# A change to a kernel

A Trainium2 kernel in raw Bass. Each change is traced through the code before it is run; then its result is given, and at the end why.

## The inputs

From the reference program:

~~~python
kernel_name = 'mk_recurrent_d2_jaxref_r8_b607f4'
~~~

The reference program's inputs, by name, type and shape:

~~~text
L0_attn_x: float32 [8, 512, 128]
L0_attn_w_qkv: float32 [128, 384]
L0_attn_b_qkv: float32 [384]
L0_attn_w_proj: float32 [128, 128]
L0_attn_b_proj: float32 [128]
L0_ffn_router_w: float32 [128, 8]
L0_ffn_w1: float32 [8, 128, 352]
L0_ffn_v1: float32 [8, 128, 352]
L0_ffn_w2: float32 [8, 352, 128]
L0_ffn_bias: float32 [128]
L1_attn_Wq: float32 [128, 128]
L1_attn_Wk: float32 [128, 128]
L1_attn_Wv: float32 [128, 128]
L1_attn_Wc: float32 [128, 128]
L1_attn_Ltri: float32 [16, 8, 8]
L1_ffn_Wr: float32 [128, 8]
L1_ffn_br: float32 [8]
L1_ffn_Wi: float32 [8, 128, 512]
L1_ffn_bi: float32 [8, 512]
L1_ffn_Wg: float32 [8, 128, 512]
L1_ffn_bg: float32 [8, 512]
L1_ffn_Wo: float32 [8, 512, 128]
L1_ffn_bo: float32 [8, 128]
L1_ffn_gamma: float32 [8, 128]
L1_ffn_beta: float32 [8, 128]
~~~

## The kernel

This version passes the check below. Parts that the changes do not touch are left out, as marked.

~~~python
from contextlib import ExitStack
import concourse.bass as bass
from concourse import mybir
F32 = mybir.dt.float32
F32R = mybir.dt.float32r
BF16 = mybir.dt.bfloat16
I32 = mybir.dt.int32
U32 = mybir.dt.uint32
ALU = mybir.AluOpType
ACT = mybir.ActivationFunctionType
AX = mybir.AxisListType.X
P = 128
EXPERTS = 8
SEQS = 8
SEQ = 512
QT = SEQ // P
TOK_TILES = SEQS * QT
# ... lines 18 to 20 left out
TILE = 512
TILES = 24
CHOICES = 2 * TOK_TILES
EPS_LN = 1e-5
EPS_EXPERT = 1e-12
def build(nc, x, w_qkv, b_qkv, w_proj, b_proj, router_w, w1, v1, w2, ffn_bias,
          Wq, Wk, Wv, Wc, Ltri, Wr, br, Wi, bi, Wg, bg, Wo, bo, gamma, beta, out):
    D = x.shape[2]
    F0 = w1.shape[2]
    F1 = Wi.shape[2]
# ... lines 31 to 38 stand in the diff
            return ctx.enter_context(nc.sbuf_tensor(name, shape, dt))
        def sem(name):
            return ctx.enter_context(nc.semaphore(name))
        ps = ctx.enter_context(nc.psum_tensor("ps", [P, 8, 512], F32))
# ... lines 43 to 49 stand in the diff
        ident = sb("ident", [P, P])
        before = sb("before", [P, P], BF16)
# ... lines 52 to 61 left out
        half = sb("half", [P, TOK_TILES])
        LOQ, LOK, BQ, BK, BV, NROWS = 0, 1, 2, 6, 10, 11
        rows = sb("rows", [1, NROWS, P])
# ... lines 65 to 75 left out
        wv_hi = sb("wv_hi", [P, D], F32R)
# ... lines 77 to 82 stand in the diff
        w3_lo = sb("w3_lo", [P, 3, D], F32R)
        ltri = sb("ltri", [P, HD])
        ldiag = sb("ldiag", [P, HEADS, HD])
        ldiagT = sb("ldiagT", [P, P])
        bdiag = sb("bdiag", [P, P])
# ... lines 88 to 90 left out
        stats = sb("stats", [P, TOK_TILES, 6])
        mv = sb("mv", [P, TOK_TILES, 2])
        veps = sb("veps", [P, TOK_TILES])
        rstd = sb("rstd", [P, TOK_TILES])
# ... lines 95 to 108 left out
        first = sb("first", [P, EXPERTS])
# ... lines 110 to 112 left out
        pos = sb("pos", [P, CHOICES], U32)
# ... lines 114 to 117 left out
        rden = sb("rden", [P, QT, 4])
# ... lines 119 to 124 stand in the diff
        emean = sb("emean", [P, 4])
        everstd = sb("everstd", [P, 2, 4])
        def stage():
            space = ExitStack()
            count = [0]
            def take(*shape, dt=F32):
                count[0] += 1
                return space.enter_context(nc.sbuf_tensor(f"stage{len(stages)}_{count[0]}", [P, *shape], dt)
                                           )[tuple([slice(None)] * (1 + len(shape)))]
            stages.append(space)
# ... lines 135 to 141 stand in the diff
        Qs = take_r(GROUPS, SEQ)
        Ks = take_r(2, SEQ)
# ... lines 144 to 154 left out
        take, take_r = stage()
# ... lines 156 to 164 left out
        take, take_r = stage()
        wu_hi = take_r(2, 2 * F1)
        wu_lo = take_r(2, 2 * F1)
        gT_hi = take_r(2, TILE)
# ... lines 169 to 175 stand in the diff
        ysb = take(2, 4, D)
# ... lines 177 to 183 stand in the diff
        ld_x = sem("ld_x")
        ld_x_again = sem("ld_x_again")
        ld_a = sem("ld_a")
        ld_b = sem("ld_b")
        zero_set = sem("zero_set")
        slots_zero = sem("slots_zero")
# ... lines 190 to 193 left out
        pe_setup = sem("pe_setup")
        setup_ev = sem("setup_ev")
        setup_done = sem("setup_done")
        two = lambda name: [sem(f"{name}{L}") for L in range(2)]
        veps_set, rstd_set, xn_set = two("veps_set"), two("rstd_set"), two("xn_set")
        tp_done, xhi_set, xlo_set = two("tp_done"), two("xhi_set"), two("xlo_set")
# ... lines 200 to 205 stand in the diff
        vec_in = [sem(f"vec_in{r}") for r in range(2)]
        w_hi_set, w_lo_set = two("w_hi_set"), two("w_lo_set")
        gT_mm, ghi_set, glo_set = two("gT_mm"), two("ghi_set"), two("glo_set")
# ... lines 209 to 217 stand in the diff
        stored = sem("stored")
        proj_mm, hi_set, lo_set, stack_set = (
            sem("proj_mm"), sem("hi_set"), sem("lo_set"), sem("stack_set"))
# ... lines 221 to 235 left out
        def spread(ap, axis, shape):
            return ap.unsqueeze(axis).to_broadcast(shape)
# ... lines 238 to 268 left out
        N_A, N_B = 8, 7
# ... lines 270 to 272 left out
        def _(sp):
# ... lines 274 to 284 left out
            sp.dma_start(ltri[:, :], Ltri.rearrange("h e f -> (h e) f")).then_inc(ld_b, 16)
# ... lines 286 to 295 stand in the diff
                for row, src in ((24, m_hi), (25, m_lo)):
# ... lines 297 to 310 left out
            def expert_loads(L):
# ... lines 312 to 314 left out
                def expert_of(i):
                    return sp.value_load(eid[0:1, bass.ds(i, 1)], min_val=0, max_val=EXPERTS - 1)
                def load_up(i, r, e=None):
                    e = expert_of(i) if e is None else e
                    for n, w in enumerate((gate, up)):
                        sp.dma_start(wraw[:, r, n * F:(n + 1) * F],
# ... lines 321 to 327 stand in the diff
                    wd = down[bass.ds(e, 1), :, :].rearrange("a f n -> (a f) n")
# ... lines 329 to 345 left out
                for i in range(2):
# ... lines 347 to 349 left out
                    if L == 1:
# ... lines 351 to 379 stand in the diff
                refill(TILES - 4, 0)
                refill(TILES - 3, 1, up=False)
                sp.wait_ge(down_mm[L], (TILES - 2) * nch)
# ... lines 383 to 395 stand in the diff
                        sp.wait_ge(qkv_mm, m + 1)
# ... lines 397 to 400 left out
            sp.wait_ge(pos_set[1], 2)
# ... lines 402 to 416 stand in the diff
            fill(before64[:, :], 1.0)
            fill(ones64[:, :], 1.0)
# ... lines 419 to 443 left out
            def outer(m):
                pool.wait_ge(qkv_set, m + 1)
                if m >= 2:
                    pool.wait_ge(kv_lo_set, m - 1)
                four = [P, HEADS, HD, HD]
                by_head = qkv[:, m % 4, :, :].rearrange("p n (h r) -> p n h r", r=HD)
# ... lines 450 to 469 stand in the diff
                def low_weights(i, r):
                    pool.wait_ge(w_hi_set[L], i + 1)
                    pool.tensor_tensor(wu_lo[:, r, 0:NW], wraw[:, r, 0:NW],
                                       wu_hi[:, r, 0:NW].bitcast(F32), ALU.subtract).then_inc(w_lo_set[L], 1)
# ... lines 474 to 536 stand in the diff
            pe.wait_ge(rows_set, 1)
            for n in range(NROWS):
                mm = pe.matmul(ps[:, 7, n:n + 1], rows[0:1, n, :], one_row[0:1, 0:1], start=True, stop=True)
# ... lines 540 to 542 left out
            for n in range(4):
                pe.transpose(ps[:, 5, n * P:(n + 1) * P], w4[:, n, :], ident[:, :])
# ... lines 545 to 574 stand in the diff
                router(SEQS - 1)
            def routing(L):
                pe.wait_ge(hot_set[L], 1)
                for e in range(EXPERTS):
                    mm = pe.matmul(ps[0:CHOICES, 3, e:e + 1],
# ... lines 580 to 685 left out
            def experts(L):
# ... lines 687 to 689 left out
                def turn(i, r, k):
                    pe.wait_ge(xg_in[L][r], (k + 1) * 16)
                    if not (isinstance(i, int) and i == 0):
# ... lines 693 to 699 stand in the diff
                    at, M = CH[L][f]
# ... lines 701 to 710 left out
                def down(i, r, f, k, fresh=False):
                    n, par = i * nch + f, (r * nch + f) % 2
                    M = CH[L][f][1]
# ... lines 714 to 723 left out
                def tile(i, r, k, fresh=False, more=True):
                    for f in range(nch):
                        if f < last:
                            up(i, r, f + 1, fresh=fresh and r == 0 and f + 1 < 2)
                        elif more:
                            up(i + 1, 1 - r, 0)
                        if f == 0 and more:
                            turn(i + 1, 1 - r, k + r)
                        down(i, r, f, k, fresh=fresh)
# ... lines 733 to 742 left out
            def chunk(m, s, k, now):
# ... lines 744 to 770 left out
                if now(-1):
# ... lines 772 to 775 left out
                    if now(-2):
# ... lines 777 to 782 stand in the diff
            pe.wait_ge(w_stack_set, 1)
            steps(pe, attend)
            pe.wait_ge(attn_set, SEQS + 1)
# ... lines 786 to 791 left out
            pe.wait_ge(attn1_set, TOK_TILES)
            experts(1)
# ... lines 794 to 803 stand in the diff
# ... lines 804 to 836 left out
            def experts(L):
                nch = len(CH[L])
                def high_rows(i, r):
                    act.wait_ge(gT_mm[L], i + 1)
# ... lines 841 to 855 stand in the diff
                        if L == 1 and f == 0:
                            act.wait_ge(dn_in[L][r], (k + 1) * 16 * NDN[L])
                        if not (first and r == 0 and f < 2):
                            act.wait_ge(h_set[L], n - 1)
                        act.wait_ge(gate_mm[L], n + 1)
                        if L == 0:
                            act.activation(gact[0:M, par, :], ps[0:M, 1 + 2 * par, :], ACT.Gelu).then_inc(act_set[L], 1)
                        else:
                            act.activation(gact[:, par, :], ps[:, 1 + 2 * par, :], ACT.Gelu,
                                           bias=ebcol[:, r, f:f + 1]).then_inc(gelu_set, 1)
# ... lines 866 to 879 stand in the diff
                with act.Fori(1, TILES // 2 - 1) as k:
# ... lines 881 to 884 left out
# ... lines 885 to 891 stand in the diff
                    act.activation(kv_hi[:, (s + 1) % 4, :], kv[:, (s + 1) % 2, :, :, :].rearrange("p h e d -> p (h e d)"),
                                   copy_f).then_inc(kv_hi_set, 1)
# ... lines 894 to 899 left out
                if now(-2):
# ... lines 901 to 903 left out
                    act.activation(attn[:, t, :] if isinstance(t, int) else
                                   attn[:, bass.ds(t, 1), :].rearrange("p a d -> p (a d)"),
                                   ps[:, 7, 0:P], copy_f).then_inc(attn1_set, 1)
# ... lines 907 to 930 stand in the diff
            def link(ins):
                ins.then_inc(dve_chain, 1)
                links[0] += 1
                dve.wait_ge(dve_chain, links[0])
            def split(hi, lo, src):
# ... lines 936 to 942 stand in the diff
                jrow = rows[0:1, :, :].rearrange("a n (j r) -> a n j r", j=4)
# ... lines 944 to 952 left out
                dve.tensor_copy(rows[0:1, BV, :], bqkv_row[0:1, 2 * D:3 * D]).then_inc(rows_set, 1)
                split(ws_hi[:, :, :, :].rearrange("p w g m -> p (w g m)"),
# ... lines 955 to 960 stand in the diff
                    lo_col = cols[:, LOQ + which:LOQ + which + 1]
                    at = (BQ, BK)[which]
# ... lines 963 to 975 left out
                dve.wait_ge(pe_setup, 3)
# ... lines 977 to 1007 stand in the diff
# ... lines 1008 to 1108 left out
            def experts(L):
                NW = 2 * (F0, F1)[L]
                nch = len(CH[L])
                def high_weights(i, r, k):
                    dve.wait_ge(up_in[L][r], (k + 1) * 32)
                    dve.tensor_copy(wu_hi[:, r, 0:NW], wraw[:, r, 0:NW]).then_inc(w_hi_set[L], 1)
# ... lines 1115 to 1128 stand in the diff
                        dve.bn_stats(estats[:, q, :], ysb[:, r, q, :]).then_inc(est_chain, 1)
                    even, odd = estats[:, :, 0:3], estats[:, :, 3:6]
                    dve.wait_ge(est_chain, i * 10 + 4)
# ... lines 1132 to 1137 left out
                    dve.tensor_scalar(eagg[:, 4, :], eagg[:, 2, :], 1.0 / D, EPS_EXPERT, ALU.mult, ALU.add
                                      ).then_inc(est_chain, 1)
                    dve.wait_ge(est_chain, i * 10 + 10)
                    dve.scalar_tensor_tensor(everstd[:, r, :], eagg[:, 3, :], 0.25, eagg[:, 4, :],
# ... lines 1142 to 1151 stand in the diff
                        dve.wait_ge(act_set[L], n + 1)
                        if not (first and r == 0 and f < 2):
                            dve.wait_ge(down_mm[L], n - 1)
                        if L == 0:
                            dve.wait_ge(up_mm[L], n + 1)
                            dve.tensor_tensor(hT[0:M, par, :], ps[0:M, 2 + 2 * par, :], gact[0:M, par, :],
                                              ALU.mult).then_inc(h_set[L], 1)
                        else:
                            dve.scalar_tensor_tensor(hT[:, par, :], gsig[:, par, :], 1.0, gact[:, par, :],
                                                     ALU.add, ALU.mult).then_inc(h_set[L], 1)
                        if f == 0 and not last:
                            high_weights(i + 1, 1 - r, k + r)
# ... lines 1164 to 1170 stand in the diff
                low_rows(0, 0)
# ... lines 1172 to 1176 left out
                k = TILES // 2 - 1
# ... lines 1178 to 1184 stand in the diff
                    r = (s + 1) % 4
# ... lines 1186 to 1202 left out
            def combine(L):
                if L == 0:
# ... lines 1205 to 1219 stand in the diff
                        ins = dve.tensor_tensor(zg[:, r, :, :], zg[:, r, :, :],
                                                spread(fbias_bc[:, :], 1, [P, QT, D]), ALU.add)
                    ins.then_inc(z_ready[L], 1)
                def add(b):
                    r = b % 2
                    dve.wait_ge(silu_set[L], b + 1)
# ... lines 1226 to 1244 stand in the diff
                ins = dve.tensor_copy(Km[g], spread(zero_col[:, :], 2, [P, 4, SEQ]))
            ins.then_inc(km_zero, 1)
            link(dve.memset(vaug[:, :, :, HD:HD + 1], 1.0))
            dve.sem_inc(attn_set, 1)
            dve.sem_inc(w_stack_set, 1)
# ... lines 1250 to 1256 stand in the diff
            combine(1)
# ... lines 1258 to 1276 left out
~~~

## The check

Each version is built for the chip and then run in the instruction-level simulator with its race detector on. The run must end, and the outputs must be finite and agree with the reference within bounds. A version can fail by a data race, a semaphore race, a deadlock, NaN or inf, wrong values, a read of memory that it has not written, or a refusal by the build. The simulator fills memory that was never written with NaN and refuses most reads of bytes that still belong to an earlier tile.

## Change 1, to the kernel above

~~~diff
--- before.py
+++ after.py
@@ -31,8 +31,10 @@
     SCALE = float(HD) ** -0.5
     CH = [[(0, 128), (128, 128), (256, F0 - 256)], [(c * 128, 128) for c in range(F1 // 128)]]
     FMAX = F1
-    slots_x = nc.dram_tensor("slots_x", [TILES * TILE, D], F32, kind="Internal").ap()
-    slots_y = nc.dram_tensor("slots_y", [TILES * TILE, D], F32, kind="Internal").ap()
+    DX = D + 1
+    slots_x = [nc.dram_tensor(f"slots_x{L}", [TILES * TILE, DX], F32, kind="Internal").ap() for L in range(2)]
+    TOKENS, TOKEN_ROW = SEQS * SEQ, TILES * TILE
+    token_y = nc.dram_tensor("token_y", [TOKEN_ROW + 2 * TOKENS, D], F32, kind="Internal").ap()
     ctx = ExitStack()
     with ctx:
         def sb(name, shape, dt=F32):
@@ -43,7 +45,7 @@
         with nc.sbuf_tensor("Km01", [P, 2, 4, SEQ], F32R) as Km01:
             pass
         xres = sb("xres", [P, TOK_TILES, D])
-        xn = sb("xn", [P, TOK_TILES, D])
+        xn = sb("xn", [P, TOK_TILES, DX])
         attn = sb("attn", [P, TOK_TILES, D])
         xT_hi = sb("xT_hi", [P, SEQS, SEQ], F32R)
         xT_lo = sb("xT_lo", [P, SEQS, SEQ], F32R)
@@ -77,6 +79,8 @@
         wv_lo = sb("wv_lo", [P, D], F32R)
         wproj = sb("wproj", [P, D])
         wrout = sb("wrout", [P, 2, EXPERTS])
+        wr_hi = sb("wr_hi", [P, 2, EXPERTS], F32R)
+        wr_lo = sb("wr_lo", [P, 2, EXPERTS], F32R)
         w4 = sb("w4", [P, 4, D])
         w4T = sb("w4T", [P, 4, D])
         w3_hi = sb("w3_hi", [P, 3, D], F32R)
@@ -119,6 +123,8 @@
         nmax = sb("nmax", [P, 2, 16])
         m_hi = sb("m_hi", [16, 2, P], F32R)
         m_lo = sb("m_lo", [16, 2, P], F32R)
+        ids = sb("ids", [P, TILES, 4], U32)
+        ids_now = sb("ids_now", [P, 2, 4], U32)
         ebcol = sb("ebcol", [P, 2, 8])
         estats = sb("estats", [P, 4, 6])
         eagg = sb("eagg", [P, 5, 4])
@@ -135,7 +141,8 @@
             return take, lambda *shape: take(*shape, dt=F32R)
         stages = []
         take, take_r = stage()
-        zeros = take(4096)
+        NZ = TILES * TILE // P
+        zeros = take(NZ, DX)
         wstack = take(2, GROUPS * 4, 32)
         stages[-1].close()
         take, take_r = stage()
@@ -169,7 +176,8 @@
         gT_lo = take_r(2, TILE)
         wraw = take(2, 2 * F1)
         wdn = take(2, 4, D)
-        xg = take(2, 4, D)
+        xg = take(2, 4, DX)
+        xb = take(2, 4, D)
         gact = take(2, TILE)
         gsig = take(2, TILE)
         hT = take(2, TILE)
@@ -177,7 +185,7 @@
         vecs = take(2, 3, D)
         stages[-1].close()
         take, take_r = stage()
-        yg = take(2, QT * 2, D)
+        yg = take(2, 2, QT, D)
         zg = take(2, QT, D)
         sg = take(2, QT, D)
         stages[-1].close()
@@ -200,6 +208,7 @@
         logit_mm, z_set, e_set = two("logit_mm"), two("z_set"), two("e_set")
         hot_set, tot_mm, carry_set = two("hot_set"), two("tot_mm"), two("carry_set")
         pos_mm, pos_set, scattered = two("pos_mm"), two("pos_set"), two("scattered")
+        row_set, ids_set, ids_now_set = two("row_set"), two("ids_set"), two("ids_now_set")
         up_in = [[sem(f"up_in{L}{r}") for r in range(2)] for L in range(2)]
         xg_in = [[sem(f"xg_in{L}{r}") for r in range(2)] for L in range(2)]
         dn_in = [[sem(f"dn_in{L}{r}") for r in range(2)] for L in range(2)]
@@ -209,9 +218,9 @@
         gate_mm, up_mm, act_set = two("gate_mm"), two("up_mm"), two("act_set")
         h_set, down_mm, y_read = two("h_set"), two("down_mm"), two("y_read")
         xb_set, y_set = sem("xb_set"), two("y_set")
-        est_chain, evar_set, erstd_set, xhat_set, gam_set = (
-            sem("est_chain"), sem("evar_set"), sem("erstd_set"), sem("xhat_set"), sem("gam_set"))
-        y_stored = [[sem(f"y_stored{L}{r}") for r in range(2)] for L in range(2)]
+        est_chain, evar_set, erstd_set, xhat_set = (
+            sem("est_chain"), sem("evar_set"), sem("erstd_set"), sem("xhat_set"))
+        rows_go, y_stored = two("rows_go"), two("y_stored")
         gelu_set, w_stack_set = sem("gelu_set"), sem("w_stack_set")
         gathered = [[sem(f"gathered{L}{r}") for r in range(2)] for L in range(2)]
         z_ready, silu_set, x_set = two("z_ready"), two("silu_set"), two("x_set")
@@ -286,10 +295,9 @@
             nb = 4 * EXPERTS
             sp.dma_start(ebias_rows[0:nb, :], bi.rearrange("e (c p) -> (e c) p", p=P)).then_inc(ld_b, 16)
             sp.dma_start(ebias_rows[nb:2 * nb, :], bg.rearrange("e (c p) -> (e c) p", p=P)).then_inc(ld_b, 16)
-            sp.wait_ge(zero_set, 1)
-            fill = slots_x.rearrange("(p a) d -> p (a d)", p=P)
-            for n in range(3):
-                sp.dma_start(fill[:, n * 4096:(n + 1) * 4096], zeros).then_inc(slots_zero, 16)
+            sp.wait_ge(zero_set, 4)
+            for L in range(2):
+                sp.dma_start(slots_x[L].rearrange("(p a) d -> p a d", p=P), zeros).then_inc(slots_zero, 16)
             def max_rows(u, r, g):
                 sp.wait_ge(mhi_set, u + 1)
                 sp.wait_ge(mlo_set, u + 1)
@@ -321,7 +329,7 @@
                                      w[bass.ds(e, 1), :, :].rearrange("a p n -> (a p) n")).then_inc(up_in[L][r], 16)
                 def load_x(i, r):
                     sp.dma_start(xg[:, r, :, :].rearrange("p k d -> p (k d)"),
-                                 slots_x[bass.ds(i * TILE, TILE), :].rearrange("(p k) d -> p (k d)", p=P)
+                                 slots_x[L][bass.ds(i * TILE, TILE), :].rearrange("(p k) d -> p (k d)", p=P)
                                  ).then_inc(xg_in[L][r], 16)
                 def load_down(i, r, e=None):
                     e = expert_of(i) if e is None else e
@@ -351,29 +359,26 @@
                         load_vecs(i, i)
                 sp.wait_ge(w_lo_set[L], 1)
                 load_up(2, 0)
-                def store_y(i, r):
-                    sp.wait_ge(y_set[1], i + 1)
-                    sp.dma_start(slots_y[bass.ds(i * TILE, TILE), :].rearrange("(p k) d -> p (k d)", p=P),
-                                 ysb[:, r, :, :].rearrange("p q d -> p (q d)")).then_inc(y_stored[1][r], 16)
-                def refill(i, r, down=True, up=True, turn_over=True):
-                    e0 = expert_of(i) if L == 1 and turn_over else None
+                def refill(i, r, down=True, up=True, later=True):
+                    e0 = expert_of(i) if L == 1 and later else None
                     e1 = expert_of(i + 1) if down else None
                     e3 = expert_of(i + 3) if up else None
                     if down:
                         sp.wait_ge(down_mm[L], i * nch)
                         load_down(i + 1, 1 - r, e1)
-                    if L == 1 and turn_over:
-                        store_y(i - 2, r)
+                    if L == 1 and later:
+                        sp.wait_ge(y_set[1], i - 1)
                         load_vecs(i, r, e0)
                     if up:
                         sp.wait_ge(w_lo_set[L], i + 2)
                         load_up(i + 3, 1 - r, e3)
                     sp.wait_ge(gT_mm[L], i + 1)
+                    sp.wait_ge(ids_set[L], i + 1)
                     if L == 1:
                         sp.wait_ge(xb_set, i + 1)
                     load_x(i + 2, r)
-                refill(0, 0, down=False, turn_over=False)
-                refill(1, 1, turn_over=False)
+                refill(0, 0, down=False, later=False)
+                refill(1, 1, later=False)
                 with sp.Fori(1, (TILES - 2) // 2 - 1) as k:
                     refill(k * 2, 0)
                     refill(k * 2 + 1, 1)
@@ -383,13 +388,28 @@
                 load_down(TILES - 1, 1)
                 if L == 1:
                     for i in (TILES - 2, TILES - 1):
-                        store_y(i - 2, i % 2)
+                        sp.wait_ge(y_set[1], i - 1)
                         load_vecs(i, i % 2)
-                    for i in (TILES - 2, TILES - 1):
-                        store_y(i, i % 2)
             sp.wait_ge(attn_set, SEQS + 1)
             sp.dma_start(xres[:, :, :], x.rearrange("s (t p) d -> p (s t) d", p=P)).then_inc(ld_x_again, 16)
+            def load_outputs(L):
+                sp.wait_ge(y_stored[L], 64 * TILES)
+                for b in range(SEQS):
+                    if b >= 2:
+                        sp.wait_ge(z_ready[L], b - 1)
+                    for n in range(2):
+                        at = TOKEN_ROW + n * TOKENS + b * SEQ
+                        sp.dma_start(yg[:, b % 2, n, :, :],
+                                     token_y[at:at + SEQ, :].rearrange("(t p) d -> p t d", p=P)
+                                     ).then_inc(gathered[L][b % 2], 16)
+                    if L == 1 and b >= 2:
+                        store_out(b - 2)
+            def store_out(b):
+                sp.wait_ge(x_set[1], b + 1)
+                sp.dma_start(out[b, :, :].rearrange("(t p) d -> p t d", p=P),
+                             xres[:, QT * b:QT * (b + 1), :]).then_inc(stored, 16)
             expert_loads(0)
+            load_outputs(0)
             def load_chunk(m, s, k, now):
                 if now(4):
                     if now(0):
@@ -402,15 +422,19 @@
             sp.wait_ge(xlo_set[1], SEQS)
             chunk_steps(sp, load_chunk)
             expert_loads(1)
-            for b in range(SEQS):
-                sp.wait_ge(x_set[1], b + 1)
-                sp.dma_start(out[b, :, :].rearrange("(t p) d -> p t d", p=P),
-                             xres[:, QT * b:QT * (b + 1), :]).then_inc(stored, 16)
+            load_outputs(1)
+            store_out(SEQS - 2)
+            store_out(SEQS - 1)
             sp.wait_ge(stored, 16 * SEQS)
         @block.gpsimd
         def _(pool):
             def fill(ap, value):
                 pool.memset(ap, value).then_inc(pool_mem, 1)
+            for n in (1, 2):
+                pool.memset(zeros[:, n * (NZ // 3):(n + 1) * (NZ // 3), :], 0.0).then_inc(zero_set, 1)
+            pool.wait_ge(zero_set, 3)
+            pool.iota(zeros[:, :, D:DX], [[1, NZ], [0, 1]], base=0, channel_multiplier=NZ,
+                      allow_small_or_imprecise_dtypes=True).then_inc(zero_set, 1)
             fill(ident[:, :], 0.0)
             fill(before[:, :], 1.0)
             fill(ones_b[:, :], 1.0)
@@ -450,20 +474,31 @@
                 pool.tensor_tensor(kv[:, m % 2, :, :, :], spread(by_head[:, 1, :, :], 2, four),
                                    spread(by_head[:, 2, :, :], 3, four), ALU.mult).then_inc(kv_set, 1)
             def norm_and_scatter(L):
-                pool.wait_ge(veps_set[L], 1)
-                pool.tensor_tensor(rstd[:, :], veps[:, :], half[:, :], ALU.pow).then_inc(rstd_set[L], 1)
-                pool.wait_ge(pos_set[L], 1)
+                for b in range(SEQS):
+                    t = slice(b * QT, (b + 1) * QT)
+                    pool.wait_ge(veps_set[L], b + 1)
+                    pool.tensor_tensor(rstd[:, t], veps[:, t], half[:, t], ALU.pow).then_inc(rstd_set[L], 1)
                 if L == 0:
-                    pool.wait_ge(slots_zero, 48)
-                if L == 1:
+                    pool.wait_ge(slots_zero, 32)
+                else:
                     for m in (0, 1):
                         outer(m)
-                for c in range(CHOICES):
-                    if L == 1 and c % 2 == 0 and c // 2 + 2 < TOK_TILES:
-                        outer(c // 2 + 2)
-                    pool.indirect_dma_start(
-                        out=slots_x, out_offset=bass.IndirectOffsetOnAxis(ap=pos[:, c:c + 1], axis=0),
-                        in_=xn[:, c // 2, :], in_offset=None).then_inc(scattered[L], 16)
+                for n in range(2):
+                    if n == 1:
+                        pool.wait_ge(scattered[L], 16 * TOK_TILES)
+                    pool.wait_ge(xn_set[L], SEQS)
+                    pool.iota(xn[:, :, D:DX], [[P, TOK_TILES], [0, 1]], base=TOKEN_ROW + n * TOKENS, channel_multiplier=1,
+                              allow_small_or_imprecise_dtypes=True).then_inc(row_set[L], 1)
+                    pool.wait_ge(row_set[L], n + 1)
+                    pool.wait_ge(pos_set[L], 1)
+                    for t in range(TOK_TILES):
+                        c = 2 * t + n
+                        m = (n * TOK_TILES + t) // 2 + 2
+                        if L == 1 and t % 2 == 0 and m < TOK_TILES:
+                            outer(m)
+                        pool.indirect_dma_start(
+                            out=slots_x[L], out_offset=bass.IndirectOffsetOnAxis(ap=pos[:, c:c + 1], axis=0),
+                            in_=xn[:, t, :], in_offset=None).then_inc(scattered[L], 16)
             def experts(L):
                 NW = 2 * (F0, F1)[L]
                 nch = len(CH[L])
@@ -474,63 +509,68 @@
                 def add_bias(i, r, k):
                     pool.wait_ge(vec_in[r], (k + 1) * 48)
                     pool.wait_ge(xg_in[L][r], (k + 1) * 16)
-                    pool.wait_ge(y_stored[L][r], (k + 1) * 16)
-                    pool.tensor_tensor(ysb[:, r, :, :], xg[:, r, :, :],
+                    if not (isinstance(i, int) and i < 2):
+                        pool.wait_ge(y_read[L], i - 1)
+                    pool.tensor_tensor(xb[:, r, :, :], xg[:, r, :, 0:D],
                                        spread(vecs[:, r, 0, :], 1, [P, 4, D]), ALU.add).then_inc(xb_set, 1)
-                def finish(i, r):
+                def root(i, r):
                     pool.wait_ge(evar_set, i + 1)
                     pool.tensor_tensor(everstd[:, r, :], everstd[:, r, :], half[:, 0:4], ALU.pow
                                        ).then_inc(erstd_set, 1)
-                    pool.wait_ge(xhat_set, i + 1)
-                    pool.tensor_tensor(ysb[:, r, :, :], ysb[:, r, :, :],
-                                       spread(vecs[:, r, 1, :], 1, [P, 4, D]), ALU.mult).then_inc(gam_set, 1)
-                    pool.wait_ge(gam_set, i + 1)
-                    pool.tensor_tensor(ysb[:, r, :, :], ysb[:, r, :, :],
-                                       spread(vecs[:, r, 2, :], 1, [P, 4, D]), ALU.add).then_inc(y_set[L], 1)
+                def rows_of_tile(i, r, stored):
+                    pool.wait_ge(ids_set[L], i + 1)
+                    if not (isinstance(i, int) and i < 2):
+                        pool.wait_ge(y_stored[L], stored * 64)
+                    pool.tensor_copy(ids_now[:, r, :], ids[:, i, :] if isinstance(i, int) else
+                                     ids[:, bass.ds(i, 1), :].rearrange("p a q -> p (a q)")).then_inc(ids_now_set[L], 1)
+                def scatter(i, r):
+                    pool.wait_ge(ids_now_set[L], i + 1)
+                    pool.wait_ge((y_read[0], y_set[1])[L], i + 1)
+                    pool.sem_inc(rows_go[L], 1)
+                    for q in range(4):
+                        pool.indirect_dma_start(
+                            out=token_y, out_offset=bass.IndirectOffsetOnAxis(ap=ids_now[:, r, q:q + 1], axis=0),
+                            in_=ysb[:, r, q, :], in_offset=None).then_inc(y_stored[L], 16)
                 low_weights(0, 0)
                 low_weights(1, 1)
                 if L == 0:
-                    with pool.Fori(1, TILES // 2) as k:
+                    def rows(i, r):
+                        rows_of_tile(i, r, i)
+                        scatter(i, r)
+                    low_weights(2, 0)
+                    rows(0, 0)
+                    with pool.Fori(1, TILES // 2 - 1) as k:
                         for r in range(2):
-                            low_weights(k * 2 + r, r)
+                            low_weights(k * 2 + r + 1, 1 - r)
+                            rows(k * 2 + r - 1, 1 - r)
+                    low_weights(TILES - 1, 1)
+                    for i in range(TILES - 3, TILES):
+                        rows(i, i % 2)
                     return
+                def tile(i, r, k, more=True):
+                    if more:
+                        low_weights(i + 1, 1 - r)
+                    rows_of_tile(i - 1, 1 - r, i - 2)
+                    add_bias(i, r, k)
+                    root(i - 1, 1 - r)
+                    if not (isinstance(i, int) and i < 2):
+                        scatter(i - 2, r)
                 add_bias(0, 0, 0)
-                low_weights(2, 0)
-                add_bias(1, 1, 0)
-                finish(0, 0)
-                with pool.Fori(1, TILES // 2 - 1) as k:
-                    low_weights(k * 2 + 1, 1)
-                    add_bias(k * 2, 0, k)
-                    finish(k * 2 - 1, 1)
-                    low_weights(k * 2 + 2, 0)
-                    add_bias(k * 2 + 1, 1, k)
-                    finish(k * 2, 0)
-                low_weights(TILES - 1, 1)
-                add_bias(TILES - 2, 0, TILES // 2 - 1)
-                finish(TILES - 3, 1)
-                add_bias(TILES - 1, 1, TILES // 2 - 1)
-                finish(TILES - 2, 0)
-                finish(TILES - 1, 1)
-            def gather(L):
-                for r in range(2):
-                    pool.wait_ge(y_stored[L][r], 16 * (TILES // 2 + 1))
-                pool.wait_ge(down_mm[L], TILES * len(CH[L]))
-                for b in range(SEQS):
-                    r = b % 2
-                    if b >= 2:
-                        pool.wait_ge(z_ready[L], b - 1)
-                    for n in range(2 * QT):
-                        c = 2 * QT * b + n
-                        pool.indirect_dma_start(
-                            out=yg[:, r, n, :], out_offset=None, in_=slots_y,
-                            in_offset=bass.IndirectOffsetOnAxis(ap=pos[:, c:c + 1], axis=0)
-                        ).then_inc(gathered[L][r], 16)
+                for i in range(1, 4):
+                    tile(i, i % 2, i // 2)
+                with pool.Fori(2, TILES // 2 - 1) as k:
+                    for r in range(2):
+                        tile(k * 2 + r, r, k)
+                tile(TILES - 2, 0, TILES // 2 - 1)
+                tile(TILES - 1, 1, TILES // 2 - 1, more=False)
+                rows_of_tile(TILES - 1, 1, TILES - 2)
+                root(TILES - 1, 1)
+                scatter(TILES - 2, 0)
+                scatter(TILES - 1, 1)
             norm_and_scatter(0)
             experts(0)
-            gather(0)
             norm_and_scatter(1)
             experts(1)
-            gather(1)
         @block.tensor
         def _(pe):
             pe.wait_ge(pool_mem, 9)
@@ -545,30 +585,30 @@
             nb = 8 * EXPERTS
             pe.transpose(ps[:, 3, 0:nb], ebias_rows[:, :], ident[0:nb, 0:nb])
             pe.transpose(ps[:, 4, 0:P], ldiag[:, :, :].rearrange("p h d -> p (h d)"), ident[:, :]).then_inc(pe_setup, 1)
-            pe.wait_ge(setup_ev, 1)
-            pe.matmul(ps[:, 4, P:2 * P], ldiagT[:, :], ldiagT[:, :], start=True, stop=True).then_inc(pe_setup, 1)
-            pe.wait_ge(setup_ev, 2)
-            pe.matmul(ps[:, 4, 2 * P:3 * P], bdiag[:, :], w4T[:, 3, :], start=True, stop=True).then_inc(pe_setup, 1)
+            def combine_weights():
+                pe.wait_ge(setup_ev, 1)
+                pe.matmul(ps[:, 4, P:2 * P], ldiagT[:, :], ldiagT[:, :], start=True, stop=True).then_inc(pe_setup, 1)
+                pe.wait_ge(setup_ev, 2)
+                pe.matmul(ps[:, 4, 2 * P:3 * P], bdiag[:, :], w4T[:, 3, :], start=True, stop=True
+                          ).then_inc(pe_setup, 1)
             def norm(L):
                 def router(b):
                     pe.wait_ge(xhi_set[L], b + 1)
                     pe.wait_ge(xlo_set[L], b + 1)
                     for t in range(QT):
                         at = (b * QT + t) * EXPERTS
-                        for n, half_x in enumerate((xT_hi, xT_lo)):
-                            mm = pe.matmul(ps[:, 2, at:at + EXPERTS],
-                                           half_x[:, b, t * P:(t + 1) * P].bitcast(F32), wrout[:, L, :],
-                                           start=(n == 0), stop=(n == 1))
+                        tok = slice(t * P, (t + 1) * P)
+                        for n, (half_x, half_w) in enumerate(((xT_hi, wr_hi), (xT_hi, wr_lo), (xT_lo, wr_hi))):
+                            mm = pe.matmul(ps[:, 2, at:at + EXPERTS], half_x[:, b, tok], half_w[:, L, :],
+                                           start=(n == 0), stop=(n == 2))
                     mm.then_inc(logit_mm[L], 1)
-                if L == 0:
-                    pe.wait_ge(ld_a, 16 * N_A)
                 for b in range(SEQS):
                     pe.wait_ge(xn_set[L], b + 1)
                     if b >= 2:
                         pe.wait_ge(xhi_set[L], b - 1)
                         pe.wait_ge(xlo_set[L], b - 1)
                     for t in range(QT):
-                        mm = pe.transpose(ps[:, b % 2, t * P:(t + 1) * P], xn[:, b * QT + t, :], ident[:, :])
+                        mm = pe.transpose(ps[:, b % 2, t * P:(t + 1) * P], xn[:, b * QT + t, 0:D], ident[:, :])
                     mm.then_inc(tp_done[L], 1)
                     if b >= 1:
                         router(b - 1)
@@ -693,7 +733,7 @@
                         pe.wait_ge(ghi_set[L], i)
                         pe.wait_ge(glo_set[L], i)
                     for q in range(4):
-                        mm = pe.transpose(ps[:, 0, q * P:(q + 1) * P], xg[:, r, q, :], ident[:, :])
+                        mm = pe.transpose(ps[:, 0, q * P:(q + 1) * P], xg[:, r, q, 0:D], ident[:, :])
                     mm.then_inc(gT_mm[L], 1)
                 def up(i, r, f, fresh=False):
                     n, par = i * nch + f, (r * nch + f) % 2
@@ -777,6 +817,7 @@
                         pe.wait_ge(y1T_set, m - 1)
                     pe.transpose(ps[:, 6, 0:P], y1[:, (s - 1) % 2, :], ident[:, :]).then_inc(y1T_mm, 1)
             norm(0)
+            combine_weights()
             routing(0)
             pe.wait_ge(setup_done, 1)
             pe.wait_ge(pos_set[0], 2)
@@ -794,10 +835,10 @@
         @block.scalar
         def _(act):
             ident_f, copy_f = ACT.Identity, ACT.Copy
-            def norm(L):
-                for b in range(SEQS):
-                    act.wait_ge(tp_done[L], b + 1)
-                    act.activation(xT_hi[:, b, :], ps[:, b % 2, :], copy_f).then_inc(xhi_set[L], 1)
+            def high_tokens(L, b):
+                act.wait_ge(tp_done[L], b + 1)
+                act.activation(xT_hi[:, b, :], ps[:, b % 2, :], copy_f).then_inc(xhi_set[L], 1)
+            def exponentials(L):
                 act.wait_ge(z_set[L], 1)
                 act.activation(elog[:, :, :], logits[:, :, :], ACT.Exp).then_inc(e_set[L], 1)
             def attend(u, g, b, now):
@@ -841,15 +882,9 @@
                     act.activation(gT_hi[:, r, :], ps[:, 0, :], copy_f).then_inc(ghi_set[L], 1)
                 def write_y(i, r, k):
                     act.wait_ge(down_mm[L], (i + 1) * nch)
-                    act.wait_ge(y_stored[L][r], (k + 1) * 16)
+                    act.wait_ge(ids_now_set[L], i + 1)
                     act.activation(ysb[:, r, :, :].rearrange("p q d -> p (q d)"), ps[:, 5 + r, :], copy_f
                                    ).then_inc(y_read[L], 1)
-                def store(i, r):
-                    if L == 1:
-                        return
-                    act.wait_ge(y_read[L], i + 1)
-                    act.dma_start(slots_y[bass.ds(i * TILE, TILE), :].rearrange("(p k) d -> p (k d)", p=P),
-                                  ysb[:, r, :, :].rearrange("p q d -> p (q d)")).then_inc(y_stored[L][r], 16)
                 def tile(i, r, k, first=False, last=False):
                     for f in range(nch):
                         n, par, M = i * nch + f, (r * nch + f) % 2, CH[L][f][1]
@@ -866,14 +901,10 @@
                             act.wait_ge(up_mm[L], n + 1)
                             act.activation(gsig[:, par, :], ps[:, 2 + 2 * par, :], ACT.Tanh, scale=0.5,
                                            bias=ebcol[:, r, 4 + f:5 + f]).then_inc(act_set[L], 1)
-                        if L == 0 and f == 0 and not (first and r == 0):
+                        if L == 0 and f == nch - 1 and not (first and r == 0):
                             write_y(i - 1, 1 - r, k - 1 + r)
                         if f == 1 and not last:
                             high_rows(i + 1, 1 - r)
-                        if f == nch - 1 and not (first and r == 0):
-                            store(i - 1, 1 - r)
-                for r in range(2):
-                    act.sem_inc(y_stored[L][r], 16)
                 high_rows(0, 0)
                 tile(0, 0, 0, first=True)
                 tile(1, 1, 0, first=True)
@@ -885,7 +916,6 @@
                 tile(k * 2 + 1, 1, k, last=True)
                 if L == 0:
                     write_y(TILES - 1, 1, k)
-                store(TILES - 1, 1)
             def chunk(m, s, k, now):
                 if now(1):
                     act.wait_ge(kv_set, m + 2)
@@ -907,24 +937,30 @@
                 if now(-1):
                     act.wait_ge(y1T_mm, m)
                     act.activation(y1T[:, (s - 1) % 2, :], ps[:, 6, 0:P], copy_f).then_inc(y1T_set, 1)
-            def gate(L):
-                for b in range(SEQS):
-                    r = b % 2
-                    act.wait_ge(z_ready[L], b + 1)
-                    if b >= 2:
-                        act.wait_ge(x_set[L], b - 1)
-                    act.activation(sg[:, r, :, :], zg[:, r, :, :], ACT.Silu).then_inc(silu_set[L], 1)
+            def gate(L, b):
+                r = b % 2
+                act.wait_ge(z_ready[L], b + 1)
+                if b >= 2:
+                    act.wait_ge(x_set[L], b - 1)
+                act.activation(sg[:, r, :, :], zg[:, r, :, :], ACT.Silu).then_inc(silu_set[L], 1)
+            for b in range(SEQS):
+                high_tokens(0, b)
+            exponentials(0)
             act.wait_ge(setup_done, 1)
-            norm(0)
-            act.wait_ge(slots_zero, 48)
+            act.wait_ge(slots_zero, 32)
             act.wait_ge(w_stack_set, 1)
             steps(act, attend)
             experts(0)
-            gate(0)
-            norm(1)
+            for b in range(SEQS + 2):
+                if b < SEQS:
+                    gate(0, b)
+                if b >= 2:
+                    high_tokens(1, b - 2)
+            exponentials(1)
             chunk_steps(act, chunk)
             experts(1)
-            gate(1)
+            for b in range(SEQS):
+                gate(1, b)
         @block.vector
         def _(dve):
             links = [0]
@@ -936,7 +972,6 @@
                 link(dve.tensor_copy(hi, src))
                 link(dve.tensor_tensor(lo, src, hi.bitcast(F32), ALU.subtract))
             def setup():
-                dve.memset(zeros, 0.0).then_inc(zero_set, 1)
                 link(dve.memset(rows[:, :, :], 0.0))
                 link(dve.memset(wstack, 0.0))
                 dve.wait_ge(ld_a, 16 * N_A)
@@ -955,6 +990,8 @@
                       ws_lo[:, :, :, :].rearrange("p w g m -> p (w g m)"),
                       wstack.rearrange("p w h r -> p (w h r)"))
                 split(wv_hi[:, :], wv_lo[:, :], wqkv[:, 2 * D:3 * D])
+                split(wr_hi[:, :, :], wr_lo[:, :, :], wrout[:, :, :])
+            def setup_end():
                 dve.wait_ge(pe_setup, 1)
                 link(dve.tensor_copy(cols[:, :], ps[:, 7, 0:NROWS]))
                 for which in range(2):
@@ -977,31 +1014,29 @@
                 dve.tensor_copy(bdiag[:, :], ps[:, 4, P:2 * P]).then_inc(setup_ev, 1)
                 dve.wait_ge(pe_setup, 4)
                 dve.tensor_copy(wcomb[:, :], ps[:, 4, 2 * P:3 * P]).then_inc(setup_done, 1)
-            def statistics(t):
-                link(dve.bn_stats(stats[:, t, :], xres[:, t, :]))
-                return dve.bn_aggr(mv[:, t, :], stats[:, t, :])
-            def norm(L):
-                if L == 0:
-                    dve.wait_ge(ld_x, 16)
-                    for t in range(TOK_TILES):
-                        link(statistics(t))
-                dve.tensor_scalar(veps[:, :], mv[:, :, 1], EPS_LN, None, ALU.add).then_inc(veps_set[L], 1)
-                dve.wait_ge(rstd_set[L], 1)
+            def statistics(L, b):
+                tiles = range(b * QT, (b + 1) * QT)
+                for t in tiles:
+                    ins = dve.bn_stats(stats[:, t, :], xres[:, t, :])
+                link(ins)
+                for t in tiles:
+                    ins = dve.bn_aggr(mv[:, t, :], stats[:, t, :])
+                link(ins)
+                t = slice(b * QT, (b + 1) * QT)
+                dve.tensor_scalar(veps[:, t], mv[:, t, 1], EPS_LN, None, ALU.add).then_inc(veps_set[L], 1)
+            def normed(L, b):
+                dve.wait_ge(rstd_set[L], b + 1)
                 if L == 1:
                     dve.wait_ge(scattered[0], 16 * CHOICES)
-                def low(b):
-                    dve.wait_ge(xhi_set[L], b + 1)
-                    dve.wait_ge(tp_done[L], b + 1)
-                    dve.tensor_tensor(xT_lo[:, b, :], ps[:, b % 2, :], xT_hi[:, b, :].bitcast(F32),
-                                      ALU.subtract).then_inc(xlo_set[L], 1)
-                for b in range(SEQS):
-                    for t in range(b * QT, (b + 1) * QT):
-                        ins = dve.tensor_scalar(xn[:, t, :], xres[:, t, :], mv[:, t, 0:1], rstd[:, t:t + 1],
-                                                ALU.subtract, ALU.mult)
-                    ins.then_inc(xn_set[L], 1)
-                    if b >= 1:
-                        low(b - 1)
-                low(SEQS - 1)
+                for t in range(b * QT, (b + 1) * QT):
+                    ins = dve.tensor_scalar(xn[:, t, 0:D], xres[:, t, :], mv[:, t, 0:1], rstd[:, t:t + 1],
+                                            ALU.subtract, ALU.mult)
+                ins.then_inc(xn_set[L], 1)
+            def low_tokens(L, b):
+                dve.wait_ge(xhi_set[L], b + 1)
+                dve.wait_ge(tp_done[L], b + 1)
+                dve.tensor_tensor(xT_lo[:, b, :], ps[:, b % 2, :], xT_hi[:, b, :].bitcast(F32),
+                                  ALU.subtract).then_inc(xlo_set[L], 1)
             def routing(L):
                 S3 = [P, TOK_TILES, EXPERTS]
                 dve.wait_ge(logit_mm[L], SEQS)
@@ -1115,14 +1150,17 @@
                 def low_rows(i, r):
                     dve.wait_ge(gT_mm[L], i + 1)
                     dve.wait_ge(ghi_set[L], i + 1)
+                    dve.tensor_copy(ids[:, i, :] if isinstance(i, int) else
+                                    ids[:, bass.ds(i, 1), :].rearrange("p a q -> p (a q)"),
+                                    xg[:, r, :, D]).then_inc(ids_set[L], 1)
                     dve.tensor_tensor(gT_lo[:, r, :], ps[:, 0, :], gT_hi[:, r, :].bitcast(F32),
                                       ALU.subtract).then_inc(glo_set[L], 1)
-                def finish(i, r):
+                def finish(i, r, k):
                     dve.wait_ge(down_mm[L], (i + 1) * nch)
                     dve.wait_ge(xb_set, i + 1)
-                    y = ysb[:, r, :, :]
-                    dve.scalar_tensor_tensor(y.rearrange("p q d -> p (q d)"), ps[:, 5 + r, :], 0.5,
-                                             y.rearrange("p q d -> p (q d)"), ALU.mult, ALU.add
+                    dve.wait_ge(ids_now_set[L], i + 1)
+                    dve.scalar_tensor_tensor(ysb[:, r, :, :].rearrange("p q d -> p (q d)"), ps[:, 5 + r, :], 0.5,
+                                             xb[:, r, :, :].rearrange("p q d -> p (q d)"), ALU.mult, ALU.add
                                              ).then_inc(y_read[L], 1)
                     dve.wait_ge(y_read[L], i + 1)
                     for q in range(4):
@@ -1142,10 +1180,16 @@
                                              ALU.mult, ALU.add).then_inc(evar_set, 1)
                 def normalize(i, r):
                     dve.wait_ge(erstd_set, i + 1)
+                    y = ysb[:, r, :, :]
                     for q in range(4):
-                        ins = dve.tensor_scalar(ysb[:, r, q, :], ysb[:, r, q, :], emean[:, q:q + 1],
-                                                everstd[:, r, q:q + 1], ALU.subtract, ALU.mult)
+                        ins = dve.scalar_tensor_tensor(y[:, q, :], y[:, q, :], emean[:, q:q + 1], vecs[:, r, 1, :],
+                                                       ALU.subtract, ALU.mult)
                     ins.then_inc(xhat_set, 1)
+                    dve.wait_ge(xhat_set, i + 1)
+                    for q in range(4):
+                        ins = dve.scalar_tensor_tensor(y[:, q, :], y[:, q, :], everstd[:, r, q:q + 1], vecs[:, r, 2, :],
+                                                       ALU.mult, ALU.add)
+                    ins.then_inc(y_set[L], 1)
                 def tile(i, r, k, first=False, last=False):
                     for f in range(nch):
                         n, par, M = i * nch + f, (r * nch + f) % 2, CH[L][f][1]
@@ -1164,7 +1208,7 @@
                         if f == 1 and not last:
                             low_rows(i + 1, 1 - r)
                         if L == 1 and f == 1 and not (first and r == 0):
-                            finish(i - 1, 1 - r)
+                            finish(i - 1, 1 - r, k - 1 + r)
                         if L == 1 and f == 2 and not (first and r == 0):
                             normalize(i - 1, 1 - r)
                 high_weights(0, 0, 0)
@@ -1178,7 +1222,7 @@
                 tile(k * 2, 0, k)
                 tile(k * 2 + 1, 1, k, last=True)
                 if L == 1:
-                    finish(TILES - 1, 1)
+                    finish(TILES - 1, 1, k)
                     normalize(TILES - 1, 1)
             def chunk(m, s, k, now):
                 if now(1):
@@ -1205,15 +1249,15 @@
                     dve.wait_ge(ld_x_again, 16)
                 def weigh(b):
                     r = b % 2
-                    dve.wait_ge(gathered[L][r], 16 * 2 * QT * (b // 2 + 1))
+                    dve.wait_ge(gathered[L][r], 16 * 2 * (b // 2 + 1))
                     if b >= 2:
                         dve.wait_ge(silu_set[L], b - 1)
                     for q in range(QT):
-                        ins = dve.tensor_scalar(zg[:, r, q, :], yg[:, r, 2 * q, :],
+                        ins = dve.tensor_scalar(zg[:, r, q, :], yg[:, r, 0, q, :],
                                                 wsel[:, b * QT + q, 0:1], None, ALU.mult)
                     link(ins)
                     for q in range(QT):
-                        ins = dve.scalar_tensor_tensor(zg[:, r, q, :], yg[:, r, 2 * q + 1, :],
+                        ins = dve.scalar_tensor_tensor(zg[:, r, q, :], yg[:, r, 1, q, :],
                                                        wsel[:, b * QT + q, 1:2], zg[:, r, q, :], ALU.mult, ALU.add)
                     if L == 0:
                         link(ins)
@@ -1226,19 +1270,32 @@
                     link(dve.tensor_tensor(sg[:, r, :, :], sg[:, r, :, :], rows_of(attn, b), ALU.mult))
                     ins = dve.tensor_tensor(rows_of(xres, b), rows_of(xres, b), sg[:, r, :, :], ALU.add)
                     ins.then_inc(x_set[L], 1)
-                    dve.wait_ge(x_set[L], b + 1)
+                for b in range(SEQS + 3):
+                    if b < SEQS:
+                        weigh(b)
+                    if 1 <= b <= SEQS:
+                        add(b - 1)
                     if L == 0:
-                        for t in range(b * QT, (b + 1) * QT):
-                            link(statistics(t))
-                for b in range(SEQS):
-                    weigh(b)
-                    if b >= 1:
-                        add(b - 1)
-                add(SEQS - 1)
+                        if 1 <= b <= SEQS:
+                            dve.wait_ge(x_set[L], b)
+                            statistics(1, b - 1)
+                        if 2 <= b <= SEQS + 1:
+                            normed(1, b - 2)
+                        if b >= 3:
+                            low_tokens(1, b - 3)
+            dve.memset(zeros[:, 0:NZ // 3, :], 0.0).then_inc(zero_set, 1)
+            dve.wait_ge(ld_x, 16)
+            for b in range(SEQS):
+                statistics(0, b)
             setup()
-            norm(0)
+            for b in range(SEQS + 1):
+                if b < SEQS:
+                    normed(0, b)
+                if b >= 1:
+                    low_tokens(0, b - 1)
+            setup_end()
             routing(0)
-            dve.wait_ge(slots_zero, 48)
+            dve.wait_ge(slots_zero, 32)
             link(dve.memset(vaug, 0.0))
             link(dve.memset(zero_col[:, :], 0.0))
             for g in range(GROUPS):
@@ -1250,7 +1307,6 @@
             steps(dve, attend)
             experts(0)
             combine(0)
-            norm(1)
             routing(1)
             chunk_steps(dve, chunk)
             experts(1)
~~~

### Trace

1. Hunks in order.
 - DRAM: `slots_x` becomes two tensors of DX = 129 columns; `slots_y` goes; `token_y` has 12288 + 8192 rows.
 - SBUF: `xn` gains a column; new `wr_hi`, `wr_lo`, `ids`, `ids_now`, `xb`; `zeros` is [96, 129]; `xg` gains a column; `yg` is reshaped.
 - Semaphores: `row_set`, `ids_set`, `ids_now_set`, `rows_go` are new; `y_stored` is one per layer; `gam_set` goes.
 - SP: new fill, no `store_y`, `load_outputs`, `store_out`.
 - GpSimd: zero fill and iota, per-sequence `rstd`, scatter by choice, `rows_of_tile`, `scatter`, new layer-1 tile order, no gather.
 - PE: `combine_weights` after `norm(0)`, router in three F32R products.
 - ACT: `write_y` moves and waits on `ids_now_set`; `gate` interleaves with `high_tokens`.
 - DVE: split setup, `statistics`/`normed`/`low_tokens`, `ids` copy, two-stage `normalize`, pipelined `combine`.

2. Zero fill. NZ = 12288/128 = 96. DVE clears 0:32, GpSimd 32:64 and 64:96, giving `zero_set` 3. `pool.wait_ge(zero_set, 3)` precedes the iota, the fourth increment, and SP waits for 4. No increment can stand in for another. Slot row p*96+a gets id p*96+a, matching `"(p a) d -> p a d"`. Two DMAs give 32, the new value in all three waits.

3. Does the larger `zeros` (49,536 B) meet an early write of a later stage? SP loads experts after `attn_set >= SEQS + 1`, which needs DVE's `sem_inc` after `slots_zero`; ACT waits `slots_zero, 32` before `attend`, GpSimd before its scatters. Closed. The SBUF total cannot be formed: many declarations are left out. The always-live growth is 128 + 128 + 416 B, and `xb` plus `xg` add 4,128 B to a shared stage.

4. Token ids. The iota gives 12288 + n*8192 + t*128 + p, below 2^24, so fp32 and the U32 casts are exact. `load_outputs` reads row 12288 + n*8192 + b*512 + t*128 + p into `yg[p, b%2, n, t]`. The column `pos[:, 2*t+n]` and weights `wsel[..., n]` agree. Empty slots carry their own slot row, below 12288, so they never overwrite a token row. The largest row is 20479, in bounds. Capacity: 16 full tiles plus at most 8 partial ones is 24.

5. Can the second iota overwrite `xn` under DMA? `pool.wait_ge(scattered[L], 16 * TOK_TILES)` is met only by all 32 DMAs issued by then. Layer 1's first iota follows `xn_set[1]`, and DVE's `normed(1, b)` waited `scattered[0], 16 * CHOICES`. The iota is read after `row_set`. Column D is not read by PE's `0:D`. Closed.

6. `outer` indexing in layer 1: n=0 gives m = 2..17, n=1 gives 18..31, with 0 and 1 before. All 32 once, ascending. They come after `xn_set` of layer 1, which does not need `outer`.

7. Layer 0 expert tail. `rows(0,0)` skips its wait. At Fori k=1: `low_weights(3,1)`, `rows(1,1)` waits `y_stored >= 64`; r=1: `low_weights(4,0)`, `rows(2,0)` waits 128. At k=10: `low_weights(22,0)`, `rows(20,0)`; then weight 23 and rows 21, 22, 23. Every wait equals all increments issued so far, so intermediate DMA counts cannot mislead. The Trainium skill's DMA page requires exactly this: only the full count means the data landed.

8. Does layer 0 cycle? ACT's `write_y(i-1)` at f=2 of tile i waits `ids_now_set >= i`. GpSimd sets it after `low_weights(i+1)`, which needs DVE `high_weights(i+1)` at f=0 of tile i, then `ids_set`, set in tile i-2, and the scatter of i-2, whose `y_read` came in ACT tile i-1. ACT's f=0 activation precedes all this. No cycle. `ysb[r]` is rewritten only after earlier scatters landed.

9. Layer 1 waits. `tile(3)`: `rows_of_tile(2, 0, 1)` waits 64; scatter(0) was issued in tile 2. Tile 10: row 9 waits 8*64, scatters 0..7 issued. Tile 23: row 22 waits 21*64, scatters 0..20 issued; then scatter(21), and row 23 waits 22*64. All exact. `ids_now[(i-1)%2]` was last read by scatter(i-3), covered by that count.

10. Layer 1 cycle check at tile i. DVE f=0 supplies `high_weights(i+1)`; GpSimd's `low_weights(i+1)` and `rows_of_tile(i-1)` follow; DVE f=1 `finish(i-1)` has `ids_now_set` i and `xb_set` i from GpSimd tile i-1. GpSimd `add_bias(i)` needs vectors i, which SP loads after `y_set >= i-1` (normalize(i-2), DVE tile i-1) and `down_mm` i*nch (PE tile i-1). `root(i-1)` then frees `normalize(i-1)` at f=2. The end works too: vectors 22 need `y_set` 21, vectors 23 need 22. No cycle.

11. Buffer reuse there. `xb[r]`: `add_bias(i)` waits `y_read >= i-1`, finish(i-2). `vecs[r]`: `y_set` follows the last read, in `normalize`. `xg[r]`: reload waits `gT_mm`, `ids_set` and `xb_set`, its three readers. `ids` is written after `gT_mm`, hence after PE's `xg_in` wait.

12. `normalize` computes (y-mean)*gamma, then *rstd+beta, with `xhat_set` waited between. The Trainium skill's VectorE page warns a same-engine dependent read needs that wait; it is present. In `statistics` each dependent step follows a `link` on the last of its in-order group.

13. Output loading. Does `yg` land on live expert buffers without the old `down_mm` wait? `y_stored` 1536 needs scatter(23), which waited `y_read`/`y_set` 24, whose writer waited `down_mm` 24*nch. Closed. `gathered` per parity rises 32 per visit; SP reissues a parity after `z_ready >= b-1`, so the previous 32 were consumed.

14. Interleaved combine, layer 0, DVE trip b: weigh(b), add(b-1), statistics(b-1), normed(b-2), low_tokens(b-3). ACT trip b: gate(b), high_tokens(b-2). add(b-1) needs gate(b-1), ACT trip b-1, ending on normed(b-3), already done. low_tokens(b-3) needs high_tokens(b-3), also ACT trip b-1. Trips 8, 9, 10 drain. For L=1, `store_out(b-2)` needs add(b-2), DVE trip b-1, whose gather was issued. Eight stores result. No cycle.

15. PE start. `wr_hi`/`wr_lo` are written in `setup()` before `normed(0)`, hence before `xn_set`, which PE waits. The removed `ld_a` wait is covered by DVE's own. `combine_weights` follows `norm(0)`; DVE's `setup_end` follows `low_tokens(0, 7)`, the last thing `norm(0)` needs. ACT reads banks 0/1 before DVE does, by `xhi_set`; PE rewrites after both, so the PSUM page's collision rule is kept.

16. Router value: hi*hi + hi*lo + lo*hi drops only lo*lo, and the groups in bank 2 run one at a time, each started once. A flipped choice between near-equal experts is possible but small.

17. Weighing: no failing line was found. The riskiest new access is the scatter from `ysb` by `ids_now`, closed by `y_stored` counts equal to all issued increments. Remaining doubt is the unseen space and semaphore totals and builder limits on the new iota. The forecast is a pass.

Verdict before the run: it passes the check (chance of passing: 80 in 100).

### Result

The version passed the check.

## Why change 1 passed

A near version failed with a data race:

~~~text
RaceCondition: Single-core race (core 0)
WRITE(token_y) without proper synchronization with prior op WRITE(token_y) that updates y_stored0 to 144, but this WRITE only waited on y_stored0 >= 128. Both are SDMA packets (numbered per (queue, engine) ring, over the whole run, in the order their producers registered them): prior is packets on SWDGE queue 0 (qPoolDynamic) engines 0,1,2,3,4,5,6,7,8,9,10,11,12,13,14,15 (#72 on engine 0); current is packets on SWDGE queue 0 (qPoolDynamic) engines 0,1,2,3,4,5,6,7,8,9,10,11,12,13,14,15 (#73 on engine 0): the two DMAs spray these bytes over their engines differently (or the simulator does not kn [cut]
[cut]
~~~

From that version to this one (the hunks that bear on the fault; 6 others are left out):

~~~diff
--- before.py
+++ after.py
@@ -34,6 +34,6 @@
     DX = D + 1
     slots_x = [nc.dram_tensor(f"slots_x{L}", [TILES * TILE, DX], F32, kind="Internal").ap() for L in range(2)]
-    TOKENS = SEQS * SEQ
-    token_y = nc.dram_tensor("token_y", [1 + 2 * TOKENS, D], F32, kind="Internal").ap()
+    TOKENS, TOKEN_ROW = SEQS * SEQ, TILES * TILE
+    token_y = nc.dram_tensor("token_y", [TOKEN_ROW + 2 * TOKENS, D], F32, kind="Internal").ap()
     ctx = ExitStack()
     with ctx:
@@ -401,5 +399,5 @@
                         sp.wait_ge(z_ready[L], b - 1)
                     for n in range(2):
-                        at = 1 + n * TOKENS + b * SEQ
+                        at = TOKEN_ROW + n * TOKENS + b * SEQ
                         sp.dma_start(yg[:, b % 2, n, :, :],
                                      token_y[at:at + SEQ, :].rearrange("(t p) d -> p t d", p=P)
@@ -433,4 +431,9 @@
             def fill(ap, value):
                 pool.memset(ap, value).then_inc(pool_mem, 1)
+            for n in (1, 2):
+                pool.memset(zeros[:, n * (NZ // 3):(n + 1) * (NZ // 3), :], 0.0).then_inc(zero_set, 1)
+            pool.wait_ge(zero_set, 3)
+            pool.iota(zeros[:, :, D:DX], [[1, NZ], [0, 1]], base=0, channel_multiplier=NZ,
+                      allow_small_or_imprecise_dtypes=True).then_inc(zero_set, 1)
             fill(ident[:, :], 0.0)
             fill(before[:, :], 1.0)
@@ -485,5 +488,5 @@
                         pool.wait_ge(scattered[L], 16 * TOK_TILES)
                     pool.wait_ge(xn_set[L], SEQS)
-                    pool.iota(xn[:, :, D:DX], [[P, TOK_TILES], [0, 1]], base=1 + n * TOKENS, channel_multiplier=1,
+                    pool.iota(xn[:, :, D:DX], [[P, TOK_TILES], [0, 1]], base=TOKEN_ROW + n * TOKENS, channel_multiplier=1,
                               allow_small_or_imprecise_dtypes=True).then_inc(row_set[L], 1)
                     pool.wait_ge(row_set[L], n + 1)
~~~

The easiest place to break was two scatters in flight naming the same row of `token_y`. `scatter` issues four indirect DMAs per tile with no wait between them. The Trainium skill's DMA page gives the rule: two DMAs on one queue are not ordered; a wait on the first one's completion semaphore orders them.

This version makes the rows distinct. `pool.iota(zeros[:, :, D:DX], [[1, NZ], [0, 1]], base=0, channel_multiplier=NZ, ...)` gives slot p*96+a its own number, 0 to 12287. An occupied slot's number is replaced by `TOKEN_ROW + n * TOKENS` plus its token, 12288 to 20479. Each id occurs once, so unordered scatters cannot overlap.

In the near version `zeros` was all zero, `token_y` had one spare row and tokens began at `base=1 + n * TOKENS`, so every empty slot wrote row 0. Its message fits. `y_stored0 >= 128` is the wait before tile 2, and 144 is that tile's first DMA. Packets #72 and #73 are neighbours, so the pair is likely q=0 and q=1 of tile 2 on row 0. Row 0 was not loaded (`at = 1 + ...`), so the race there hit only a dump row.

On a chip. No chip run of this version is shown, and a pass in the simulator leaves that open.

The trace in hindsight. The forecast was right. Step 4 decided it: empty slots "carry their own slot row". It drew from this only that token rows are safe, not that unordered scatters cannot collide. Step 17 credits the `y_stored` counts for the riskiest access; they protect reuse of `ysb` and `ids_now`, and the near version shows a count of 128 does not order DMAs inside one tile.

Step 6 is false for two calls: "They come after `xn_set` of layer 1". `outer(0)` and `outer(1)` stand before `pool.wait_ge(xn_set[L], SEQS)`. Nothing follows from it, since the `rstd` loop precedes them.

Step 4 has a false stride in both of its row formulas. `TOKENS` is 8 * 512 = 4096, so the rows are 12288 + n*4096 + the token, not n*8192; its largest row, 20479, holds only with 4096. The conclusion stands, since the iota and `load_outputs` use the same `n * TOKENS`. In step 10 only `xb_set` i comes from GpSimd tile i-1; `ids_now_set` i comes from `rows_of_tile(i - 1, ...)` in tile i.

The pass settles the doubts on space, semaphores and the iota. The exclusion of an SBUF total rested on left-out lines.

To carry over. When indirect scatters are issued without waits between them, check that their row indices are distinct, padding rows included; a shared dump row is an unordered write even if it is not read.
